# A change to a kernel

A Trainium2 kernel in raw Bass. Each change is traced through the code before it is run; then its result is given, and at the end why.

## The inputs

From the reference program:

~~~python
kernel_name = 'mk_metaformer_d1_conv_nhwc256_r2_c9ecb4'
~~~

The reference program's inputs, by name, type and shape:

~~~text
x: float32 [16, 32, 32, 128]
L0_conv_w1: float32 [1, 1, 128, 32]
L0_conv_b1: float32 [1, 1, 1, 32]
L0_conv_w2: float32 [3, 3, 128, 32]
L0_conv_b2: float32 [1, 1, 1, 32]
L0_conv_w3: float32 [1, 1, 128, 1]
L0_conv_b3: float32 [1, 1, 1, 1]
L0_ffn_W_gat: float32 [128, 16]
L0_ffn_att_src: float32 [4, 4]
L0_ffn_att_dst: float32 [4, 4]
L0_ffn_b_gat: float32 [16]
L0_ffn_ln_gamma: float32 [16]
L0_ffn_ln_beta: float32 [16]
L0_ffn_W1: float32 [4, 128, 256]
L0_ffn_b1: float32 [4, 256]
L0_ffn_W2: float32 [4, 256, 128]
L0_ffn_b2: float32 [4, 128]
L0_ffn_edge_index: int32 [2, 524288]
~~~

## The kernel

This version passes the check below. Parts that the changes do not touch are left out, as marked.

~~~python
from contextlib import ExitStack
from itertools import chain, islice
import concourse.bass as bass
from concourse import mybir
F32, I32, BF16 = mybir.dt.float32, mybir.dt.int32, mybir.dt.bfloat16
ALU, ACT, AX = mybir.AluOpType, mybir.ActivationFunctionType, mybir.AxisListType
P = 128
N_IMG, IMG_H, IMG_W, C = 16, 32, 32, 128
M = N_IMG * IMG_H * IMG_W
E = 524288
HEADS, EXPERTS = 4, 4
HE = HEADS * EXPERTS
HID = 2 * C
GROUPS, IMGS = 4, 4
TILES = IMGS * IMG_H * IMG_W // P
CHUNK = 512
CHUNKS = TILES * P // CHUNK
TPC = CHUNK // P
PADH, PADW = IMG_H + 2, IMG_W + 2
QUAD = 32
TAPS = [(dy, dx) for dy in range(3) for dx in range(3)]
FFN_CHUNKS = M // CHUNK
ROW = E // P
LISTS = 2
LROW = ROW // LISTS
LIST = E // LISTS
SRC_BITS = 14
KEY_BIAS = 512
REAL_END, VALID_END = M, 2 * M
BLOCKS = LROW // P
LEVELS = 7
BANK_T = 4
EVACS = BLOCKS // BANK_T
STRIDE = 64
PIVOTS = LROW // STRIDE
SHARE = 8
SPAN = 3
WINDOW = SPAN * STRIDE
GROUPS_OF_NODES = 2 * P // SHARE
WIN_COLS = 8
WIN_BUFS, PAIR_J = 2, 2
PIV_BATCH = 4
PIV_BATCHES = PIVOTS // PIV_BATCH
WIN_BATCHES = GROUPS_OF_NODES // WIN_COLS
RUN = 64
WIDTH = HEADS + HE
COLS = 8
TRIPS = LROW // (2 * COLS)
PER_TRIP = 2 * COLS * P
MID_TRIPS = 20
EARLY_TRIPS = 31
MIDDLE = EARLY_TRIPS + 1
SPREAD_TRIPS = 33
ALL_TRIPS = MIDDLE + SPREAD_TRIPS
PAY_BLOCKS = LISTS * TRIPS * 2
PAY_ROWS = (PAY_BLOCKS + 2 * ALL_TRIPS) * COLS * P
SLOTS = 24
NODES = 4
NODE_GROUPS = P // NODES
RING = 4
SUPERS = NODE_GROUPS // RING
WIDE = RING * NODES
TERMS = SLOTS + 1
PASSES = LISTS * NODE_GROUPS
NEG = -1e30
STEPS = [(23, 3), (44, 8), (44, 8), (44, 8)]
AHEAD, BETWEEN, AFTER_SWAPS, COUNTING = 12, 1, 1, 2
FIRST_CHUNKS = AHEAD + BETWEEN + AFTER_SWAPS + COUNTING
ROUND_MAGIC = 12582912.0
def trips_before(n):
    return MIDDLE + (SPREAD_TRIPS * (n + 1) >> 5)
def issued_before(n):
    ahead = lambda i: min(ALL_TRIPS, trips_before(i) + 1) if i >= 0 else MIDDLE
    return ahead(n) - ahead(n - 1)
def key_bits_as_float(j):
    import numpy as np
    return float(np.array((j + KEY_BIAS) << SRC_BITS, np.int32).view(np.float32))
def program(nc, x, w1, b1, w2, b2, w3, b3, w_gat, att_src, att_dst, b_gat, ln_gamma, ln_beta,
            ffn_w1, ffn_b1, ffn_w2, ffn_b2, edge_index, out):
    ctx = ExitStack()
    with ctx:
        def sb(name, shape, dt=F32):
            return ctx.enter_context(nc.sbuf_tensor(name, shape, dt))
        def ps(name, shape, dt=F32):
            return ctx.enter_context(nc.psum_tensor(name, shape, dt))
        def sem(name):
            return ctx.enter_context(nc.semaphore(name))
        def bc(ap, axis, shape):
            return ap.unsqueeze(axis).to_broadcast(shape)
        x1_dram = nc.dram_tensor("x1_dram", [M, C], F32).ap()
        node_dram = nc.dram_tensor("node_dram", [M, WIDTH], F32).ap()
        adst_dram = nc.dram_tensor("adst_dram", [M, HEADS], F32).ap()
        keys_dram = [nc.dram_tensor(f"keys_dram{a}", [LIST + WINDOW], F32).ap() for a in range(LISTS)]
        ye_dram = nc.dram_tensor("ye_dram", [FFN_CHUNKS, P, TPC * CHUNK], F32).ap()
        payload = nc.dram_tensor("payload", [PAY_ROWS, WIDTH], F32).ap()
        KA, KB, KC = sb("KA", [P, ROW]), sb("KB", [P, ROW]), sb("KC", [P, ROW])
        XT = sb("XT", [P, M])
        XG = sb("XG", [P, TILES * C])
        ARENA_A = sb("ARENA_A", [P, IMGS * PADH * PADW])
        ARENA_D = sb("ARENA_D", [P, IMGS * PADH * PADW])
        ARENA_Y = sb("ARENA_Y", [P, 4 * CHUNK])
        x_tiles = XG[:, :].rearrange("p (t c) -> p t c", c=C)
        A1 = ARENA_A[:, :].rearrange("p (i a b) -> p i a b", i=IMGS, b=PADW)
        Y = [ARENA_Y[:, i * CHUNK:(i + 1) * CHUNK].rearrange("p (t c) -> p t c", c=C) for i in range(2)]
        YT = [ARENA_Y[:, (2 + i) * CHUNK:(3 + i) * CHUNK] for i in range(2)]
        HH = ARENA_A[:, 0:8 * CHUNK].rearrange("p (m n) -> p m n", n=CHUNK)
        YE = [ARENA_D[:, h * 2048:(h + 1) * 2048].rearrange("p (t n) -> p t n", n=CHUNK) for h in range(2)]
        zeros = XT[:, (GROUPS - 1) * TILES * P:(GROUPS - 1) * TILES * P + P * WIDTH]
        node_rows = XG[:, 0:P * WIDTH].rearrange("p (l f) -> p l f", f=WIDTH)
        def node4(arena, at):
            return arena[:, at:at + P * HEADS].rearrange("p (l g) -> p l g", g=HEADS)
        a_dst, run_max, denom = (node4(XG, P * WIDTH + i * P * HEADS) for i in range(3))
        agg = ARENA_Y[:, 0:P * HE].rearrange("p (l f) -> p l f", f=HE)
        tmp16 = KA[:, 0:P * HE].rearrange("p (l f) -> p l f", f=HE)
        tmp_a, tmp_b = node4(KA, P * HE), node4(KA, P * HE + P * HEADS)
        slot_rows = [k[:, at:at + NODES * TERMS * WIDTH].rearrange("p (c k w) -> p c k w", c=NODES, w=WIDTH)
                     for k, at in ((KA, 0), (KC, 320))]
        tail_x = [XG[:, k * CHUNK:(k + 1) * CHUNK].rearrange("p (t c) -> p t c", c=C) for k in range(RING)]
        ye_in = [XT[:, k * TPC * CHUNK:(k + 1) * TPC * CHUNK] for k in range(RING)]
        work = KB[:, LROW:]
        e_buf = work[:, 0:NODES * TERMS * HEADS]
        exps = e_buf.rearrange("p (c k g) -> p c k g", c=NODES, g=HEADS)
        unused = work[:, 400:400 + NODES * SLOTS].rearrange("p (c k) -> p c k", k=SLOTS)
        g4 = [work[:, 496 + WIDE * i:496 + WIDE * (i + 1)] for i in range(3)]
        den_g, score_g, weight_g, gate_g = (work[:, 544 + 4 * WIDE * i:544 + 4 * WIDE * (i + 1)].rearrange(
            "p (c x) -> p c x", c=WIDE) for i in range(4))
        agg_g, sq_g, greater, equal = (work[:, 800 + HE * WIDE * i:800 + HE * WIDE * (i + 1)].rearrange(
            "p (c f) -> p c f", c=WIDE) for i in range(4))
        starts = ARENA_D[:, 4096:4096 + LISTS * 2 * (P + 1)].rearrange("p (g l) -> p g l", l=P + 1)
        degree = KA[:, 3072:3072 + LISTS * 2 * P].rearrange("p (g l) -> p g l", l=P)
        win_f = KC[:, 320:320 + 2 * P]
        windows = [XG[:, i * WIN_COLS * WINDOW:(i + 1) * WIN_COLS * WINDOW].rearrange("p (c w) -> p c w", w=WINDOW)
                   for i in range(WIN_BUFS)]
        below = KA[:, 0:PAIR_J * WIN_COLS * WINDOW // 2].bitcast(BF16).rearrange(
            "p (j c w) -> p j c w", j=PAIR_J, w=WINDOW)
        hots = [k[:, at:at + PIV_BATCH * 192].bitcast(BF16) for k, at in ((KC, 1216), (XG, 3072))]
        hot_hi = [k[:, 0:PIV_BATCH * 2 * P].rearrange("p (t n) -> p t n", n=2 * P) for k in hots]
        hot_lo = [k[:, PIV_BATCH * 2 * P:].rearrange("p (t n) -> p t n", n=P) for k in hots]
        win_at = KC[:, 832:832 + GROUPS_OF_NODES]
        found = KC[:, 896:896 + WIN_COLS * SHARE].rearrange("p (c j) -> p c j", j=SHARE)
        end_keys = KC[0:1, 1024:1024 + WINDOW]
        ident, ones = sb("ident", [P, P]), sb("ones", [P, P])
        before = sb("before", [P, P])
        signs, part_i = sb("signs", [P, 9]), sb("part_i", [P, 1], I32)
        sign_bits = sb("sign_bits", [P, 8], I32)
        cw1, cw1_blocks = sb("cw1", [P, QUAD]), sb("cw1_blocks", [QUAD, 4, QUAD])
        comp, comp_d = (KC[0:QUAD, i * 1024:i * 1024 + 4 * (P + 4)].rearrange("p (i n) -> p i n", i=4) for i in range(2))
        w3_row, rec_a, rec_b = (KC[:, 2048 + i * P:2048 + (i + 1) * P] for i in range(3))
        E1, e1_bias = sb("E1", [P, P]), sb("e1_bias", [P, 1])
        cw2, cb2 = sb("cw2", [P, 9, QUAD]), sb("cb2", [P, 1])
        w3_col, b3_in = sb("w3_col", [P, 1]), sb("b3_in", [1, P])
        T3, b3_row = sb("T3", [P, P]), sb("b3_row", [1, P])
        node_w = sb("node_w", [P, 2 * HEADS + HE])
        att, att_w = sb("att", [P, 2, HE]), sb("att_w", [P, 2, HE])
        W1, b1c = sb("W1", [P, EXPERTS, HID]), sb("b1c", [P, 8])
        W2, b2r = sb("W2", [P, 8, C]), sb("b2r", [1, EXPERTS * C])
        bn, mean_var = sb("bn", [P, TILES, 6]), sb("mean_var", [P, TILES, 2])
        rstd, rstd1, shift, std = (sb(n, [P, TILES]) for n in ("rstd", "rstd1", "shift", "std"))
        node_out = sb("node_out", [P, TILES, 2 * HEADS + HE])
        key_counts, key_totals = sb("key_counts", [P, 2 * LISTS]), sb("key_totals", [P, 2 * LISTS])
        counts_f, counts_i = sb("counts_f", [1, 8]), sb("counts_i", [1, 8], I32)
        iota_i, iota_f = sb("iota_i", [P, 2 * P], I32), sb("iota_f", [P, 2 * P])
        piv_i, piv_f = sb("piv_i", [P, 3, PIVOTS], I32), sb("piv_f", [P, 2, PIVOTS])
        hist = sb("hist", [P, 2, P])
        counted = hist[:, :, :].rearrange("p g l -> p (g l)")
        cum = KC[:, 576:576 + 2 * P].rearrange("p (g l) -> p g l", l=P)
        hist_tot, hist_off = sb("hist_tot", [P, 2]), sb("hist_off", [P, 2])
        win_i, thresholds = sb("win_i", [P, 2 * P], I32), sb("thresholds", [P, 2 * P])
        last_degree, max_deg = sb("last_degree", [P, P]), sb("max_deg", [P, 1])
        src_buf = [sb(f"src_buf{h}", [P, COLS], I32) for h in range(2)]
        row_buf = [[KC[:, at + h * COLS * WIDTH:at + (h + 1) * COLS * WIDTH].rearrange("p (t f) -> p t f", f=WIDTH)
                    for h in range(2)] for at in (0, 2400, 2720)]
        last_row = sb("last_row", [P, WIDTH])
        slot_iota = sb("slot_iota", [P, SLOTS])
        starts_t, ends_t, degree_t = (sb(n, [P, P]) for n in ("starts_t", "ends_t", "degree_t"))
        starts_x, ends_x = (sb(n, [P, LISTS * P]) for n in ("starts_x", "ends_x"))
        slot_idx = sb("slot_idx", [P, P], I32)
        slot_left = sb("slot_left", [P, NODES])
        extra_idx = sb("extra_idx", [P, NODES], I32)
        short_f, short_i = sb("short_f", [1, NODE_GROUPS]), sb("short_i", [1, NODE_GROUPS], I32)
        lower_i, lower = sb("lower_i", [P, 2, HE], I32), sb("lower", [P, HE])
        gat_par = sb("gat_par", [P, 3, HE])
        beat = sb("beat", [P, P])
        TA = [ps(f"TA{i}", [P, CHUNK]) for i in range(2)]
        MB = [ps(f"MB{i}", [P, CHUNK]) for i in range(2)]
        Z = ps("Z", [P, 2, CHUNK])
        hidden_out = ps("hidden_out", [P, 2, CHUNK])
        PF = [hidden_out[:, i, :] for i in range(2)]
        H = MB[0][:, 0:2 * P].rearrange("p (g l) -> p g l", l=P)
        PO = MB[1]
        def conv_out(i):
            return hidden_out if i % 2 else Z
        names = """weights_in consts edges_in x_in comp_pe comp_dve
            var_ready std_ready norm_ready y_ready xres_ready yt_ready yt_out step1_ready a1_out
            conv_stage rewritten relu_out step3_ready x1_ready node_ready node_out_done node_stored x1_stored
            zeros_stored hid_ready hid_out exp_ready exp_out
            dve_chain counted totals_ready trips_ready
            rows_sorted keys_transposed keys_evacuated keys_stored sources_ready
            hot_ready hist_done hist_tot_ready offsets_ready spread_ready spread_t window_rounds_ready
            starts_ready end_keys_ready end_keys_stored
            boundary_ready max_deg_ready max_deg_t rounds_ready
            extra_idx_ready extra_e_ready extra_e_exp extra_chain
            gpsimd_turns nodes_in init_args init_exps vector_turns sync_turns
            degree_ready starts_turned catch_up_ready slot_idx_ready e_ready e_exp
            score_var score_std logits_ready logits_exp init_done""".split()
        S = {n: sem(n) for n in names}
        extra_gathered = [sem(f"extra_gathered{t}") for t in range(NODES)]
        swap_ready, swapped = ([sem(f"{n}{a}") for a in range(LISTS)] for n in ("swap_ready", "swapped"))
        src_copied, rows_gathered, rows_stored = (
            [[sem(f"{n}{a}{h}") for h in range(2)] for a in range(3)]
            for n in ("src_copied", "rows_gathered", "rows_stored"))
        slots_gathered, slots_used, ye_stored = (
            [sem(f"{n}{h}") for h in range(2)] for n in ("slots_gathered", "slots_used", "ye_stored"))
        tail_in, tail_done, tail_out = ([sem(f"{n}{k}") for k in range(RING)]
                                        for n in ("tail_in", "tail_done", "tail_out"))
        win_in = [[sem(f"win_in{a}{b}") for b in range(WIN_BATCHES)] for a in range(LISTS)]
        win_idx_ready, windows_counted, window_chain = (
            [sem(f"{n}{a}") for a in range(LISTS)] for n in ("win_idx_ready", "windows_counted", "window_chain"))
        block = ctx.enter_context(nc.Block())
        x_groups = x.rearrange("b h w c -> (b h w) c").rearrange("(g t p) c -> g p t c", t=TILES, p=P)
        x1_groups = x1_dram.rearrange("(g t p) c -> g p t c", t=TILES, p=P)
        x1_chunks = x1_dram.rearrange("(s t p) c -> s p t c", t=TPC, p=P)
        out_chunks = out.rearrange("b h w c -> (b h w) c").rearrange("(s t p) c -> s p t c", t=TPC, p=P)
        node_groups = node_dram.rearrange("(g t p) c -> g p t c", t=TILES, p=P)
        adst_groups = adst_dram.rearrange("(g t p) c -> g p t c", t=TILES, p=P)
        listed = payload[0:LISTS * LIST + SLOTS]
        payload_cols = payload.rearrange("(c q t) f -> c q t f", t=COLS, q=P)
        key_windows = [keys.rearrange("(r w) -> r w", w=STRIDE) for keys in keys_dram]
        half = lambda k, a: k[:, a * LROW:(a + 1) * LROW]
        key_cols = [half(KA, a).rearrange("p (c q t) -> p c t q", q=P, t=COLS) for a in range(LISTS)]
        keys_t = [half(KB, a).rearrange("q (p j) -> q j p", j=BLOCKS) for a in range(LISTS)]
        by_head = lambda ap: ap.rearrange("p l (g x) -> p l g x", g=HEADS)
        N_WEIGHTS = 24
        NORMS = GROUPS * 2 * CHUNKS
        def extra_list_trips(eng):
            eng.wait_ge(S["trips_ready"], 1)
            return eng.value_load(counts_i[0:1, 0:1], min_val=1, max_val=TRIPS)
        def extra_list_steps(eng):
            eng.wait_ge(S["rounds_ready"], 1)
            return eng.value_load(counts_i[0:1, 4:5], min_val=1, max_val=PASSES * -(-LIST // SLOTS))
        def catch_up_trips(eng):
            eng.wait_ge(S["catch_up_ready"], 1)
            return eng.value_load(counts_i[0:1, 1:2], min_val=1, max_val=TRIPS)
        def window_rounds(eng, a):
            eng.wait_ge(S["window_rounds_ready"], a + 1)
            return eng.value_load(counts_i[0:1, 2 + a:3 + a], min_val=1, max_val=LIST // WINDOW + 1)
        def swap_quadrants(eng, a, turns=range(3)):
            for n in turns:
                dist = (1, 2, 1)[n]
                eng.wait_ge(swap_ready[a], n + 1)
                for q in range(4):
                    to, frm = QUAD * q, QUAD * (q ^ dist)
                    eng.dma_start(half(KB, a)[to:to + QUAD, :], half(KC if n == 1 else KA, a)[frm:frm + QUAD, :]
                                  ).then_inc(swapped[a], 16)
        def store_keys(eng, a):
            eng.wait_ge(S["rows_sorted"], a + 1)
            eng.dma_start(keys_dram[a][0:LIST].rearrange("(p f) -> p f", p=P), half(KA, a)
                          ).then_inc(S["keys_stored"], 16)
        @block.sync
        def _(sp):
            sp.dma_start(x_tiles, x_groups[0]).then_inc(S["x_in"], 16)
            edge_rows = edge_index.rearrange("a (p f) -> a p f", p=P)
            sp.dma_start(KA[:, :].bitcast(I32), edge_rows[0]).then_inc(S["edges_in"], 16)
            sp.dma_start(KB[:, :].bitcast(I32), edge_rows[1]).then_inc(S["edges_in"], 16)
            loads = [
                (cw1[:, :], w1.rearrange("a b c n -> (a b c) n")),
                (cw1_blocks[:, :, :], w1.rearrange("a b (j k) n -> k (a b j) n", k=QUAD)),
                (comp[:, 0, P:P + 1], b1.rearrange("a b c n -> n (a b c)")),
                (cw2[:, :, :], w2.rearrange("a b c n -> c (a b) n")),
            ] + [(cb2[QUAD * q:QUAD * (q + 1), :], b2.rearrange("a b c n -> n (a b c)")) for q in range(4)] + [
                (w3_row, w3.rearrange("a b c n -> (a b n) c").to_broadcast([P, P])),
                (w3_col[:, :], w3.rearrange("a b c n -> c (a b n)")),
                (b3_in[0:1, 0:1], b3.rearrange("a b c n -> (a b c) n")),
                (node_w[:, HEADS:HEADS + HE], w_gat),
                (att[:, 0, :], att_src.rearrange("a b -> (a b)").unsqueeze(0).to_broadcast([P, HE])),
                (att[:, 1, :], att_dst.rearrange("a b -> (a b)").unsqueeze(0).to_broadcast([P, HE])),
                (W1[:, :, :], ffn_w1.rearrange("e k n -> k e n")),
                (b1c[:, :], ffn_b1.rearrange("e (m p) -> p (e m)", p=P)),
                (W2[:, 0:4, :], ffn_w2[0:2].rearrange("e (k p) n -> p (e k) n", p=P)),
                (W2[:, 4:8, :], ffn_w2[2:4].rearrange("e (k p) n -> p (e k) n", p=P)),
                (b2r[:, 0:2 * C], ffn_b2[0:2].rearrange("e n -> (e n)").unsqueeze(0)),
                (b2r[:, 2 * C:], ffn_b2[2:4].rearrange("e n -> (e n)").unsqueeze(0)),
            ] + [(gat_par[:, i, :], a.unsqueeze(0).to_broadcast([P, HE]))
                 for i, a in enumerate((b_gat, ln_gamma, ln_beta))]
            for dst, src in loads:
                sp.dma_start(dst, src, allow_slow_non_contiguous=True).then_inc(S["weights_in"], 16)
            assert len(loads) == N_WEIGHTS - 1
            sp.wait_ge(S["consts"], 1)
            for a in range(LISTS):
                sp.dma_start(payload[a * LIST:(a + 1) * LIST].rearrange("(a p b) f -> p a (b f)", p=P, b=P),
                             bc(zeros, 1, [P, LIST // (P * P), P * WIDTH])).then_inc(S["zeros_stored"], 16)
            sp.dma_start(payload[LISTS * LIST:LISTS * LIST + SLOTS], zeros[0:SLOTS, 0:WIDTH]).then_inc(S["zeros_stored"], 16)
            for g in range(GROUPS):
                sp.wait_ge(S["x1_ready"], CHUNKS * (g + 1))
                sp.dma_start(x1_groups[g], x_tiles).then_inc(S["x1_stored"], 16)
                sp.wait_ge(S["node_out_done"], CHUNKS * (g + 1))
                sp.dma_start(node_groups[g], node_out[:, :, 0:WIDTH]).then_inc(S["node_stored"], 16)
                sp.dma_start(adst_groups[g], node_out[:, :, WIDTH:]).then_inc(S["node_stored"], 16)
                sp.wait_ge(S["x1_stored"], 16 * (g + 1))
                sp.wait_ge(S["y_ready"], 2 * CHUNKS * (g + 1))
                if g + 1 < GROUPS:
                    sp.dma_start(x_tiles, x_groups[g + 1]).then_inc(S["x_in"], 16)
            sp.wait_ge(S["zeros_stored"], 16 * (LISTS + 1))
            for a in (1, 2):
                for h in range(2):
                    sp.sem_inc(rows_stored[a][h], 16)
            def waited():
                sp.sem_inc(S["sync_turns"], 1)
            def store_rows(trip, beside=0):
                done = trip - (trip >= MIDDLE)
                for h in range(2):
                    sp.wait_ge(rows_gathered[0][h], (done + 1) * (16 * COLS))
                    sp.dma_start(payload_cols[beside + (trip * 2 + h)], row_buf[0][h][:, :, :]).then_inc(rows_stored[0][h], 16)
            def store_more_rows(a, i, first):
                for h in range(2):
                    sp.wait_ge(rows_gathered[a][h], (i + 1) * (16 * COLS))
                    waited()
                    sp.dma_start(payload_cols[((i + first) & (2 * TRIPS - 1)) * 2 + h], row_buf[a][h][:, :, :]
                                 ).then_inc(rows_stored[a][h], 16)
            sp.wait_ge(S["end_keys_ready"], 1)
            for a in range(LISTS):
                sp.dma_start(keys_dram[a][LIST:].unsqueeze(0), end_keys
                             ).then_inc(S["end_keys_stored"], 16)
            store_keys(sp, 0)
            for trip in range(EARLY_TRIPS):
                store_rows(trip)
            with sp.Fori(0, extra_list_trips(sp)) as i:
                store_more_rows(1, i, TRIPS)
            with sp.Fori(0, catch_up_trips(sp)) as i:
                store_more_rows(2, i, EARLY_TRIPS)
            beside = sp.value_load(counts_i[0:1, 5:6], min_val=0, max_val=PAY_BLOCKS)
            trips = iter(range(MIDDLE, ALL_TRIPS))
            for n in range(NODE_GROUPS):
                sg, k = n // RING, n % RING
                for trip in islice(trips, issued_before(n)):
                    store_rows(trip, beside)
                if k == RING - 2:
                    if sg == 0:
                        sp.wait_ge(S["init_done"], 1)
                        sp.wait_ge(S["hid_ready"], 8 * FIRST_CHUNKS)
                    for j in range(RING):
                        if sg:
                            sp.wait_ge(tail_out[j], sg * 16)
                        sp.wait_ge(ye_stored[j % 2], sg * (8 * RING) + 16 * (j // 2 + 1))
                        sp.dma_start(tail_x[j], x1_chunks[sg * RING + j]).then_inc(tail_in[j], 16)
                        sp.dma_start(ye_in[j], ye_dram[sg * RING + j]).then_inc(tail_in[j], 16)
            for h in range(2):
                sp.wait_ge(rows_stored[0][h], (ALL_TRIPS - 1) * 16)
        @block.gpsimd
        def _(pool):
            pool.memset(zeros, 0.0).then_inc(S["consts"], 1)
            pool.memset(ident[:, :], 0.0).then_inc(S["consts"], 1)
            pool.memset(before[:, :], 1.0).then_inc(S["consts"], 1)
            pool.wait_ge(S["consts"], 3)
            pool.affine_select(out=ident[:, :], in_=ident[:, :], compare_op=ALU.not_equal, fill=1.0,
                               base=0, pattern=[[-1, P]], channel_multiplier=1).then_inc(S["consts"], 1)
            pool.affine_select(out=before[:, :], in_=before[:, :], compare_op=ALU.is_gt, fill=0.0,
                               base=0, pattern=[[1, P]], channel_multiplier=-1).then_inc(S["consts"], 1)
            pool.memset(ones[:, :], 1.0).then_inc(S["consts"], 1)
            pool.iota(part_i[:, :], [[0, 1]], 0, 1).then_inc(S["consts"], 1)
            pool.iota(iota_i[:, :], [[1, 2 * P]], 0, 0).then_inc(S["consts"], 1)
            pool.iota(win_i[:, :], [[M, 2], [1, P]], KEY_BIAS, P).then_inc(S["consts"], 1)
            pool.memset(ARENA_A[:, :], 0.0).then_inc(S["consts"], 1)
            swap_quadrants(pool, 0)
            def settled(eng):
                eng.sem_inc(S["gpsimd_turns"], 1)
            def gather_rows(trip):
                done = trip - (trip >= MIDDLE)
                for h in range(2):
                    if done:
                        pool.wait_ge(rows_stored[0][h], done * 16)
                    for t in range(COLS):
                        col = (2 * trip + h) * COLS + t
                        pool.indirect_dma_start(
                            row_buf[0][h][:, t, :], None, node_dram,
                            bass.IndirectOffsetOnAxis(ap=KB[:, col:col + 1].bitcast(I32), axis=0)
                        ).then_inc(rows_gathered[0][h], 16)
            def gather_more_rows(a, i, first):
                for h in range(2):
                    col = pool.snap(((i + first) & (2 * TRIPS - 1)) * (2 * COLS) + h * COLS)
                    pool.wait_ge(rows_stored[a][h], 16 + i * 16)
                    settled(pool)
                    pool.tensor_copy(src_buf[h][:, :], KB[:, bass.ds(col, COLS)].bitcast(I32)
                                     ).then_inc(src_copied[a][h], 1)
                    pool.wait_ge(src_copied[a][h], i + 1)
                    settled(pool)
                    for t in range(COLS):
                        pool.indirect_dma_start(
                            row_buf[a][h][:, t, :], None, node_dram,
                            bass.IndirectOffsetOnAxis(ap=src_buf[h][:, t:t + 1], axis=0)
                        ).then_inc(rows_gathered[a][h], 16)
            def gather_windows(a):
                pool.wait_ge(S["end_keys_stored"], 16 * LISTS)
                pool.wait_ge(S["keys_stored"], 16 * (a + 1))
                with pool.Fori(0, window_rounds(pool, a)) as r:
                    pool.wait_ge(win_idx_ready[a], r + 1)
                    for b in range(WIN_BATCHES):
                        pool.wait_ge(windows_counted[a], r * WIN_BATCHES + b + 1)
                        settled(pool)
                        for k in range(WIN_COLS):
                            col = b * WIN_COLS + k
                            pool.indirect_dma_start(
                                windows[b % WIN_BUFS][:, k, :], None, key_windows[a],
                                bass.IndirectOffsetOnAxis(ap=win_i[:, col:col + 1], axis=0)).then_inc(win_in[a][b], 16)
            pool.wait_ge(S["sources_ready"], 1)
            pool.wait_ge(S["node_stored"], 32 * GROUPS)
            for trip in range(MID_TRIPS):
                gather_rows(trip)
            for a in range(LISTS):
                gather_windows(a)
            for trip in range(MID_TRIPS, EARLY_TRIPS):
                gather_rows(trip)
            pool.wait_ge(S["sources_ready"], 2)
            list_trips = extra_list_trips(pool)
            with pool.Fori(0, list_trips) as i:
                gather_more_rows(1, i, TRIPS)
            for h in range(2):
                pool.wait_ge(rows_gathered[1][h], list_trips * (16 * COLS))
            settled(pool)
            late_trips = catch_up_trips(pool)
            with pool.Fori(0, late_trips) as i:
                gather_more_rows(2, i, EARLY_TRIPS)
            for a, count in ((1, list_trips), (2, late_trips)):
                for h in range(2):
                    pool.wait_ge(rows_stored[a][h], 16 + count * 16)
            settled(pool)
            for h in range(2):
                pool.wait_ge(rows_stored[0][h], EARLY_TRIPS * 16)
            with pool.Fori(0, extra_list_steps(pool)) as i:
                pool.wait_ge(S["extra_idx_ready"], i + 1)
                settled(pool)
                for t in range(NODES):
                    pool.indirect_dma_start(
                        slot_rows[0][:, t, 0:SLOTS, :].rearrange("p k w -> p (k w)"), None, listed,
                        bass.IndirectOffsetOnAxis(ap=extra_idx[:, t:t + 1], axis=0)).then_inc(extra_gathered[t], 16)
            pool.wait_ge(S["slot_idx_ready"], 1)
            trips = iter(range(MIDDLE, ALL_TRIPS))
            for n in range(NODE_GROUPS):
                h = n % 2
                for trip in islice(trips, issued_before(n)):
                    gather_rows(trip)
                for i in range(2):
                    pool.wait_ge(rows_stored[0][i], 16 * (trips_before(n) - 1))
                if n >= 2:
                    pool.wait_ge(slots_used[h], n // 2)
                else:
                    pool.wait_ge(S["init_done"], 1)
                for t in range(NODES):
                    at = n * NODES + t
                    pool.indirect_dma_start(
                        slot_rows[h][:, t, 0:SLOTS, :].rearrange("p k w -> p (k w)"), None, listed,
                        bass.IndirectOffsetOnAxis(ap=slot_idx[:, at:at + 1], axis=0)).then_inc(slots_gathered[h], 16)
        @block.tensor
        def _(pe):
            pe.wait_ge(S["consts"], 10)
            pe.wait_ge(S["weights_in"], 16 * (N_WEIGHTS - 1))
            pe.transpose(TA[0][0:QUAD, 0:P], cw1[:, :], ident[:, :]).then_inc(S["comp_pe"], 1)
            for i in range(3):
                pe.wait_ge(S["comp_dve"], 2 + 2 * i)
                pe.matmul(TA[1][0:QUAD, 0:P + 1], cw1_blocks[:, i, :], comp_d[:, i, 0:P + 1],
                          start=True, stop=True).then_inc(S["comp_pe"], 1)
            pe.wait_ge(S["comp_dve"], 7)
            for i in range(4):
                last = pe.transpose(MB[0][:, QUAD * i:QUAD * (i + 1)], comp[:, i, 0:P], ident[0:QUAD, 0:QUAD])
            last.then_inc(S["comp_pe"], 1)
            pe.wait_ge(S["comp_dve"], 8)
            def norm_step1(g):
                for k in range(CHUNKS + 1):
                    n, j = g * 2 * CHUNKS + k, g * CHUNKS + k - 1
                    if k < CHUNKS:
                        transpose_chunk(n)
                    if k >= 1:
                        pe.wait_ge(S["yt_out"], n)
                        if k >= 3:
                            pe.wait_ge(S["a1_out"], j - 1)
                        elif g:
                            pe.wait_ge(S["node_out_done"], g * CHUNKS)
                        pe.matmul(MB[j % 2][:, :], E1[:, :], YT[(n - 1) % 2], start=True, stop=True
                                  ).then_inc(S["step1_ready"], 1)
            def norm_nodes(g):
                for k in range(CHUNKS + 1):
                    n, j = g * 2 * CHUNKS + CHUNKS + k, g * CHUNKS + k - 1
                    if k < CHUNKS:
                        transpose_chunk(n)
                    if k >= 1:
                        pe.wait_ge(S["yt_out"], n)
                        if k >= 3:
                            pe.wait_ge(S["node_out_done"], j - 1)
                        else:
                            pe.wait_ge(S["x1_ready"], (g + 1) * CHUNKS)
                        for t in range(TPC):
                            tok = (j * TPC + t) * P
                            last = pe.matmul(MB[j % 2][:, t * P:t * P + 2 * HEADS + HE], XT[:, tok:tok + P],
                                             node_w[:, :], start=True, stop=True)
                        last.then_inc(S["node_ready"], 1)
            def transpose_chunk(n):
                pe.wait_ge(S["y_ready"], n + 1)
                if n >= 2:
                    pe.wait_ge(S["yt_out"], n - 1)
                for t in range(TPC):
                    last = pe.transpose(TA[n % 2][:, t * P:(t + 1) * P], Y[n % 2][:, t, :], ident[:, :])
                last.then_inc(S["yt_ready"], 1)
            def convolution(g):
                for i in range(4):
                    if i == 0:
                        pe.wait_ge(S["a1_out"], CHUNKS * (g + 1))
                        if g:
                            pe.wait_ge(S["relu_out"], g * 16 - 4)
                    else:
                        pe.wait_ge(S["rewritten"], g * 12 + 4 * i)
                        if i >= 2:
                            pe.wait_ge(S["relu_out"], g * 16 + 4 * (i - 1))
                        elif g:
                            pe.wait_ge(S["relu_out"], g * 16)
                    for half in range(2):
                        for t, (dy, dx) in enumerate(TAPS):
                            y0 = half * (IMG_H // 2) + dy
                            for q in range(IMGS):
                                last = pe.matmul(conv_out(i)[QUAD * q:QUAD * (q + 1), half, :], cw2[:, t, :],
                                                 A1[:, q, y0:y0 + IMG_H // 2, dx:dx + IMG_W],
                                                 start=t == 0, stop=True, skip_group_check=True)
                    last.then_inc(S["conv_stage"], 1)
            def step3(g):
                pe.wait_ge(S["relu_out"], g * 16 + 16)
                for c in range(CHUNKS):
                    j = g * CHUNKS + c
                    if c >= 2:
                        pe.wait_ge(S["x1_ready"], j - 1)
                    for t in range(TPC):
                        tok = (j * TPC + t) * P
                        pe.matmul(MB[j % 2][:, t * P:(t + 1) * P], XT[:, tok:tok + P], T3[:, :],
                                  start=True, stop=False, skip_group_check=True)
                        last = pe.matmul(MB[j % 2][:, t * P:(t + 1) * P], ones[0:1, :], b3_row[:, :],
                                         start=False, stop=True, skip_group_check=True)
                    last.then_inc(S["step3_ready"], 1)
            for g in range(GROUPS):
                norm_step1(g)
                convolution(g)
                step3(g)
                norm_nodes(g)
            pe.wait_ge(S["counted"], 1)
            pe.wait_ge(S["node_out_done"], CHUNKS * GROUPS)
            pe.matmul(MB[0][:, 0:2 * LISTS], ones[:, :], key_counts[:, :], start=True, stop=True
                      ).then_inc(S["totals_ready"], 1)
            def experts(n):
                for m in range(8):
                    pe.wait_ge(S["hid_out"], n * 8 + m + 1)
                    pe.matmul(PF[m % 2][:, :], W1[:, m // 2, (m % 2) * P:(m % 2) * P + P],
                              XT[:, n * CHUNK:(n + 1) * CHUNK], start=True, stop=True).then_inc(S["hid_ready"], 1)
                pe.wait_ge(S["hid_out"], n * 8 + 10)
# ... lines 551 to 559 left out
            for a in range(LISTS):
                pe.wait_ge(S["rows_sorted"], a + 1)
                for n in range(a * EVACS, (a + 1) * EVACS):
                    if n >= 2:
                        pe.wait_ge(S["keys_evacuated"], n - 1)
                    for q in range(BANK_T):
                        j = BANK_T * n + q
                        last = pe.transpose(TA[n % 2][:, q * P:(q + 1) * P], key_cols[j // BLOCKS][:, (j % BLOCKS) // COLS, j % COLS, :], ident[:, :])
                    last.then_inc(S["keys_transposed"], 1)
                if a == 0:
# ... lines 570 to 605 left out
        def _(act):
            act.wait_ge(S["consts"], 10)
            def norm_chunk(n, k):
                if n >= 2:
                    act.wait_ge(S["yt_ready"], n - 1)
                for t in range(TPC):
                    tt = TPC * k + t
                    last = act.activation(Y[n % 2][:, t, :], x_tiles[:, tt, :], ACT.Identity,
                                          scale=rstd[:, tt:tt + 1], bias=shift[:, tt:tt + 1])
                last.then_inc(S["y_ready"], 1)
# ... lines 616 to 659 left out
            def roots(n):
                act.wait_ge(S["var_ready"], n + 1)
                act.activation(std[:, :], std[:, :], ACT.Sqrt).then_inc(S["std_ready"], 1)
# ... lines 663 to 682 left out
            def hidden(n):
                for m in range(8):
                    act.wait_ge(S["hid_ready"], n * 8 + m + 1)
                    act.activation(HH[:, m, :], PF[m % 2][:, :], ACT.Gelu, bias=b1c[:, m:m + 1]
                                   ).then_inc(S["hid_out"], 1)
            def outputs(n):
                if n >= 2:
                    act.wait_ge(ye_stored[n % 2], 16 * (n // 2))
                for t in range(TPC):
                    act.wait_ge(S["exp_ready"], n * TPC + t + 1)
                    act.activation(YE[n % 2][:, t, :], Z[:, t % 2, :], ACT.Copy).then_inc(S["exp_out"], 1)
                act.wait_ge(S["exp_out"], 2 + (n + 1) * TPC)
                act.dma_start(ye_dram[n], YE[n % 2].rearrange("p t n -> p (t n)")).then_inc(ye_stored[n % 2], 16)
            def evacuate_keys(a):
                for n in range(a * EVACS, (a + 1) * EVACS):
                    act.wait_ge(S["keys_transposed"], n + 1)
                    k = BANK_T * (n % EVACS)
                    act.activation(keys_t[a][:, k:k + BANK_T, :], TA[n % 2][:, :].rearrange("p (q c) -> p q c", c=P),
                                   ACT.Copy).then_inc(S["keys_evacuated"], 1)
            chunks = iter(range(FFN_CHUNKS))
            def feed_forward(count):
                for n in islice(chunks, count):
                    hidden(n)
                    outputs(n)
# ... lines 707 to 720 left out
            act.dma_start(a_dst, adst_dram.rearrange("(l p) f -> p l f", p=P)).then_inc(S["nodes_in"], 16)
            act.dma_start(last_row[:, :], node_dram[M - 1:M, :].to_broadcast([P, WIDTH])).then_inc(S["nodes_in"], 16)
            act.wait_ge(S["init_args"], 1)
            act.activation(tmp_a, tmp_a, ACT.Exp)
# ... lines 725 to 728 left out
            def store_results(sg):
                for k in range(RING):
                    act.wait_ge(tail_done[k], sg + 1)
                    act.dma_start(out_chunks[sg * RING + k], tail_x[k]).then_inc(tail_out[k], 16)
            def attention(n):
                act.wait_ge(S["e_ready"], n + 1)
                act.activation(e_buf, e_buf, ACT.Exp).then_inc(S["e_exp"], 1)
# ... lines 736 to 755 left out
        def _(dve):
            links = [0]
            def link(ins):
                links[0] += 1
                ins.then_inc(S["dve_chain"], 1)
                dve.wait_ge(S["dve_chain"], links[0])
# ... lines 762 to 764 left out
            def normalise(n, eps):
                for t in range(TILES):
                    last = dve.bn_aggr(mean_var[:, t, :], bn[:, t, :])
                link(last)
                ts(std[:, :], mean_var[:, :, 1], eps, None, ALU.add).then_inc(S["var_ready"], 1)
                dve.wait_ge(S["std_ready"], n + 1)
                link(dve.reciprocal(rstd[:, :], std[:, :]))
                link(ts(rstd1[:, :], rstd[:, :], 1.0, None, ALU.add))
                link(tt(shift[:, :], mean_var[:, :, 0], rstd[:, :], ALU.mult))
                ts(shift[:, :], shift[:, :], -1.0, None, ALU.mult).then_inc(S["norm_ready"], 1)
            def token_stats(g):
                dve.wait_ge(S["x_in"], 16 * (g + 1))
                for t in range(TILES):
                    last = dve.bn_stats(bn[:, t, :], x_tiles[:, t, :])
                link(last)
                if g:
                    dve.wait_ge(S["y_ready"], 2 * CHUNKS * g)
                normalise(2 * g, 1e-6)
# ... lines 783 to 812 left out
            def make_keys():
                A, B, Cc = KA[:, :], KB[:, :], KC[:, :]
                Ai, Bi, Ci = A.bitcast(I32), B.bitcast(I32), Cc.bitcast(I32)
                for m in range(8):
# ... lines 817 to 833 left out
            def totals():
                dve.wait_ge(S["totals_ready"], 1)
                link(cp(key_totals[:, :], MB[0][:, 0:2 * LISTS]))
                n = counts_f[0:1, 0:1]
                link(ts(n, key_totals[0:1, 2:3], 1.0 / PER_TRIP, 0.5 - 0.5 / PER_TRIP, ALU.mult, ALU.add))
                link(ts(n, n, ROUND_MAGIC, None, ALU.add))
                link(ts(n, n, -ROUND_MAGIC, 1.0, ALU.add, ALU.max))
                cp(counts_i[0:1, 0:1], n).then_inc(S["trips_ready"], 1)
            def exchange(src, dst, run, stride, n=LROW):
                if 2 * run <= n:
                    def part(b, d, h):
                        return b.rearrange("p (b d g h j) -> p b d g h j", d=2, g=run // (2 * stride), h=2,
                                           j=stride)[:, :, d, :, h, :]
                    turns = (0, 1)
                else:
                    def part(b, d, h):
                        return b.rearrange("p (g h j) -> p g h j", h=2, j=stride)[:, :, h, :]
# ... lines 851 to 855 left out
            def split_keys():
                a, b = KA[:, :], KC[:, :]
                run = 2
                while run <= RUN:
# ... lines 860 to 877 left out
            def row_steps(keys, other):
                a, b = keys, other
                stride = LROW // 2
                while stride:
                    exchange(a, b, 2 * LROW, stride)
                    a, b = b, a
                    stride //= 2
                    yield
            def quadrant_step(which, keys, frm, copy):
                swaps[which] += 1
                dve.sem_inc(swap_ready[which], 1)
                yield
                dve.wait_ge(swapped[which], 64 * swaps[which])
                link(stt(keys, copy, -1.0, frm, ALU.mult, ALU.min))
            def sort_keys(which):
                keys, copy, other = (half(k, which) for k in (KA, KB, KC))
                def times_sign(col, frm=keys):
                    link(ts(keys, frm, signs[:, col:col + 1], None, ALU.mult))
                a, b = keys, other
                run = RUN
                while run < LROW:
                    stride = run // 2
                    while stride:
# ... lines 901 to 907 left out
                for m in range(1, LEVELS + 1):
# ... lines 909 to 923 left out
                    for s in range(min(m, 5) - 1, -1, -1):
                        exchange(a, b, (1 << m) if m < 5 else LROW, 1 << s)
                        a, b = b, a
                        yield
# ... lines 928 to 938 left out
            def sort_steps(n, a=0):
                for _ in range(n):
                    next(sorting[a], None)
# ... lines 942 to 944 left out
            for g in range(GROUPS):
# ... lines 946 to 948 left out
                for c in range(CHUNKS):
                    j = g * CHUNKS + c
                    dve.wait_ge(S["step3_ready"], j + 1)
                    dve.wait_ge(S["xres_ready"], j + 1)
                    flat = XG[:, c * CHUNK:(c + 1) * CHUNK]
                    tt(flat, flat, MB[j % 2][:, :], ALU.add).then_inc(S["x1_ready"], 1)
                    dve.wait_ge(S["x1_ready"], j + 1)
# ... lines 956 to 965 left out
            def sources(a):
                dve.wait_ge(S["keys_evacuated"], (a + 1) * EVACS)
                k = half(KB, a).bitcast(I32)
                ts(k, k, (1 << SRC_BITS) - 1, None, ALU.bitwise_and).then_inc(S["sources_ready"], 1)
            def find_starts(a):
# ... lines 971 to 1010 left out
                link(dve.memset(counted, 0.0))
                dve.sem_inc(windows_counted[a], WIN_BUFS)
                WINDOW_OPS = WIN_BATCHES * (2 * SHARE // PAIR_J + 1) + 2
                with dve.Fori(0, window_rounds(dve, a)) as r:
                    done = [0]
                    def window_link(ins):
                        done[0] += 1
                        ins.then_inc(window_chain[a], 1)
                        dve.wait_ge(window_chain[a], r * WINDOW_OPS + done[0])
                    for b in range(WIN_BATCHES):
                        dve.wait_ge(win_in[a][b], (r + 1) * (16 * WIN_COLS))
                        cols = slice(WIN_COLS * SHARE * b, WIN_COLS * SHARE * (b + 1))
                        shape = [P, PAIR_J, WIN_COLS, WINDOW]
                        for j in range(0, SHARE, PAIR_J):
                            limits = shared(thresholds[:, cols])[:, :, j:j + PAIR_J].rearrange("p c j -> p j c")
                            window_link(tt(below, bc(windows[b % WIN_BUFS], 1, shape), bc(limits, 3, shape), ALU.is_lt))
                            window_link(red(found[:, :, j:j + PAIR_J].rearrange("p c j -> p j c"), below, AX.X, ALU.add))
                        dve.sem_inc(windows_counted[a], 1)
                        window_link(tt(shared(counted[:, cols]), shared(counted[:, cols]), found, ALU.add))
# ... lines 1030 to 1120 left out
            def waits_done():
                dve.sem_inc(S["vector_turns"], 1)
            by_slot = [P, NODES, SLOTS, HEADS]
            split = lambda ap: ap.rearrange("p c k (g x) -> p (c k) g x", g=HEADS)
            def scores(rows, cols, then, settle=lambda: None):
                e = exps[:, :, 0:SLOTS, :]
                ts(exps[:, :, SLOTS, :], run_max[:, cols, :], 0.0, None, ALU.add)
                ts(rows[:, :, SLOTS, HEADS:], agg[:, cols, :], 0.0, None, ALU.add)
                then(tt(e, rows[:, :, 0:SLOTS, 0:HEADS], bc(a_dst[:, cols, :], 2, by_slot), ALU.add))
                then(stt(e, e, 0.2, e, ALU.mult, ALU.max))
                then(stt(e, bc(unused, 3, by_slot), NEG, e, ALU.mult, ALU.add))
                settle()
                then(red(run_max[:, cols, :], exps.rearrange("p c k g -> p c g k"), AX.X, ALU.max))
                return tt(exps, exps, bc(run_max[:, cols, :], 2, [P, NODES, TERMS, HEADS]), ALU.subtract)
            def sums(rows, cols, then, settle=lambda: None):
                so_far = exps[:, :, SLOTS, :]
                then(tt(split(rows[:, :, :, HEADS:]), split(rows[:, :, :, HEADS:]),
                        bc(exps.rearrange("p c k g -> p (c k) g"), 3, [P, NODES * TERMS, HEADS, EXPERTS]), ALU.mult))
                then(tt(so_far, so_far, denom[:, cols, :], ALU.mult))
                settle()
                red(denom[:, cols, :], exps.rearrange("p c k g -> p c g k"), AX.X, ALU.add)
                return red(agg[:, cols, :], rows[:, :, :, HEADS:].rearrange("p c k f -> p c f k"), AX.X, ALU.add)
            EXTRA_OPS = 10
            with dve.Fori(0, extra_list_steps(dve)) as i:
                done = [0]
                def extra_link(ins):
                    done[0] += 1
                    ins.then_inc(S["extra_chain"], 1)
                    dve.wait_ge(S["extra_chain"], i * EXTRA_OPS + done[0])
# ... lines 1150 to 1223 left out
_INS = ['x', 'L0_conv_w1', 'L0_conv_b1', 'L0_conv_w2', 'L0_conv_b2', 'L0_conv_w3', 'L0_conv_b3', 'L0_ffn_W_gat',
        'L0_ffn_att_src', 'L0_ffn_att_dst', 'L0_ffn_b_gat', 'L0_ffn_ln_gamma', 'L0_ffn_ln_beta', 'L0_ffn_W1',
        'L0_ffn_b1', 'L0_ffn_W2', 'L0_ffn_b2', 'L0_ffn_edge_index']
def kernel(**inputs):
# ... lines 1228 to 1233 left out
    for name in _INS:
        a = _np.ascontiguousarray(inputs[name])
        arrays[f"in_{name}_dram"] = a
        args.append(nc.dram_tensor(f"in_{name}_dram", a.shape, _mybir.dt.from_np(a.dtype), kind="ExternalInput").ap())
    out = nc.dram_tensor("out_dram", (16, 32, 32, 128), _mybir.dt.float32, kind="ExternalOutput").ap()
# ... lines 1239 to 1242 left out
~~~

## The check

Each version is built for the chip and then run in the instruction-level simulator with its race detector on. The run must end, and the outputs must be finite and agree with the reference within bounds. A version can fail by a data race, a semaphore race, a deadlock, NaN or inf, wrong values, a read of memory that it has not written, or a refusal by the build. The simulator fills memory that was never written with NaN and refuses most reads of bytes that still belong to an earlier tile. The race detector takes semaphore waits and drains, with what follows from them, as order. Queue order serves between TensorE's matmuls and transposes, except in the row-tile case below; on another engine it does not order a compute instruction's write after an earlier compute instruction's read, whatever the distance. It also counts as data races, when nothing orders them, two engines on one PSUM bank and 32-partition quadrant, reads included; two matmuls from different row tiles of one tiling mode into one bank and quadrant; and two Pool instructions in which different Q7 cores both read or both write the same 16 partitions, the cores being counted from each operand's start partition. A wait on an engine's compute instruction covers its earlier compute instructions. Most reads of SBUF or PSUM bytes last written under another tensor's name are refused, padding included.

## Change 1, to the kernel above

~~~diff
--- before.py
+++ after.py
@@ -38,7 +38,7 @@
 WINDOW = SPAN * STRIDE
 GROUPS_OF_NODES = 2 * P // SHARE
 WIN_COLS = 8
-WIN_BUFS, PAIR_J = 2, 2
+WIN_BUFS, PAIR_J = 4, 2
 PIV_BATCH = 4
 PIV_BATCHES = PIVOTS // PIV_BATCH
 WIN_BATCHES = GROUPS_OF_NODES // WIN_COLS
@@ -47,7 +47,8 @@
 COLS = 8
 TRIPS = LROW // (2 * COLS)
 PER_TRIP = 2 * COLS * P
-MID_TRIPS = 20
+FIRST_TRIPS = 20
+MID_TRIPS = 27
 EARLY_TRIPS = 31
 MIDDLE = EARLY_TRIPS + 1
 SPREAD_TRIPS = 33
@@ -129,8 +130,8 @@
         starts = ARENA_D[:, 4096:4096 + LISTS * 2 * (P + 1)].rearrange("p (g l) -> p g l", l=P + 1)
         degree = KA[:, 3072:3072 + LISTS * 2 * P].rearrange("p (g l) -> p g l", l=P)
         win_f = KC[:, 320:320 + 2 * P]
-        windows = [XG[:, i * WIN_COLS * WINDOW:(i + 1) * WIN_COLS * WINDOW].rearrange("p (c w) -> p c w", w=WINDOW)
-                   for i in range(WIN_BUFS)]
+        windows = [k[:, at:at + WIN_COLS * WINDOW].rearrange("p (c w) -> p c w", w=WINDOW)
+                   for k, at in ((XG, 0), (XG, WIN_COLS * WINDOW), (ARENA_Y, 0), (KC, LROW))]
         below = KA[:, 0:PAIR_J * WIN_COLS * WINDOW // 2].bitcast(BF16).rearrange(
             "p (j c w) -> p j c w", j=PAIR_J, w=WINDOW)
         hots = [k[:, at:at + PIV_BATCH * 192].bitcast(BF16) for k, at in ((KC, 1216), (XG, 3072))]
@@ -404,10 +405,12 @@
                                 bass.IndirectOffsetOnAxis(ap=win_i[:, col:col + 1], axis=0)).then_inc(win_in[a][b], 16)
             pool.wait_ge(S["sources_ready"], 1)
             pool.wait_ge(S["node_stored"], 32 * GROUPS)
-            for trip in range(MID_TRIPS):
+            for trip in range(FIRST_TRIPS):
                 gather_rows(trip)
-            for a in range(LISTS):
-                gather_windows(a)
+            gather_windows(0)
+            for trip in range(FIRST_TRIPS, MID_TRIPS):
+                gather_rows(trip)
+            gather_windows(1)
             for trip in range(MID_TRIPS, EARLY_TRIPS):
                 gather_rows(trip)
             pool.wait_ge(S["sources_ready"], 2)
~~~

### Trace

1. The diff, hunk by hunk.
- `WIN_BUFS` goes 2 to 4. It sizes the index `b % WIN_BUFS` and the credit `dve.sem_inc(windows_counted[a], WIN_BUFS)`.
- `FIRST_TRIPS = 20` is new and `MID_TRIPS` goes 20 to 27.
- `windows` becomes four views: XG 0:1536, XG 1536:3072, ARENA_Y 0:1536, KC 2048:3584.
- Pool order becomes rows 0..19, windows(0), rows 20..26, windows(1), rows 27..30.

2. Shapes. WINDOW = 3*64 = 192 and WIN_COLS = 8, so one buffer is 1536 fp32 columns. KC has ROW = 4096 columns, so 2048+1536 = 3584 fits. ARENA_Y has 2048 columns, so 1536 fits. Nothing is allocated, so there is no space question. Each view splits into `(c w)` exactly, and `windows[..][:, k, :]` is a contiguous run of 192. The operands stay in SBUF, legal for the gather and for the VectorE compare.

3. Credits. GROUPS_OF_NODES = 2*128/8 = 32, so WIN_BATCHES = 4 and each batch owns one buffer. Pool waits `windows_counted[a] >= r*4+b+1`. With a credit of 4, round 0 needs 1, 2, 3, 4, all met at once. Round 1 batch 0 needs 5, which is the credit plus the increment after batch 0 of round 0. That increment follows the `window_link` after the last compare of that batch, so the buffer has been read. Round 1 batch 3 needs 8, after batch 3 is counted. Reuse is exact, with neither deadlock nor early overwrite within one list.

4. Could list 1's first gathers meet list 0's last reads? The credit for `windows_counted[1]` is given by a later DVE `sem_inc`. It stands behind list 0's window loop, whose links wait for every compare. This is ordered.

5. Do the semaphores stay well formed? `win_in[a][b]` has one semaphore per list and batch, and DVE waits `(r+1)*128`. Eight gathers of 16 make 128. Batch b of round r+1 is issued only after batch b of round r was counted, so full counts are seen. WINDOW_OPS is 4*(8+1)+2 and does not depend on WIN_BUFS.

6. Row trips. `gather_rows` is called with trips 0..30 in unchanged order, and the SP still runs `store_rows` over 31 trips. For trip 20, Pool waits `rows_stored[0][h] >= 320`, which SP supplies without any window event. Rows 20..26 use KC 0:320, disjoint from all four windows. Does putting seven trips before windows(1) close a cycle? DVE waits for `win_in[1]` and Pool waits for SP, whose store needs only `rows_gathered`. SP in turn needs earlier `end_keys_ready` and `keys_stored`, both before windows(0). No cycle appears.

7. XG 0:3072 is unchanged. It ends where the second `hots` buffer begins, at 3072.

8. ARENA_Y 0:1536 covers Y[0], Y[1] and YT[0]. Their last readers are the TensorE transposes and `norm_step1` matmuls. Pool has waited `node_stored >= 128`, which follows `node_out_done` for all groups and the node matmuls before that. Earlier use is closed. Later, `agg` occupies ARENA_Y 0:2048. Its initialisation goes with `node_rows` in XG, which the windows already shared, though those lines are left out.

9. KC 2048:3584 before the windows. `w3_row`, `rec_a` and `rec_b` belong to setup. `half(KC, 1)` is scratch for sorting list 1. Is that sort over when windows(0) lands? On PE both lists are transposed in one loop over `rows_sorted`, with only an `if a == 0` branch between; the DVE order is left out. Finishing both sorts first fits, but it cannot be confirmed from the print.

10. KC 2048:3584 after the windows. `row_buf` stands at KC 0, 2400 and 2720, each set 320 wide. So `row_buf[1]` is 2400:2720 and `row_buf[2]` is 2720:3040, both wholly inside `windows[3]`. Before the change the windows did not touch KC.

11. What orders `row_buf[1]` writes after the last batch-3 window of list 1? In a one-round run, Pool passes `windows_counted[1] >= 4` on the initial credit alone and issues eight gathers into KC 2048:3584. Pool never waits on `win_in`. It then runs rows 27..30, which wait only on `rows_stored[0]`. Next come `sources_ready >= 2` and `trips_ready >= 1`. In `gather_more_rows(1, 0, TRIPS)` the waits are `rows_stored[1][h] >= 16`, met by SP's initial `sem_inc`, and `src_copied[1][h]`, which is Pool's own copy.

12. Testing each as a closer. `trips_ready` comes from `totals()`, fed by a TensorE matmul issued before the experts, with no tie to windows. `rows_stored[0]` follows row gathers, not the window compares. The Trainium skill's DMA page says two DMAs through the same engine are not ordered, and that only the full completion semaphore orders them, so issue order on the Pool queue does not help. What remains is `sources_ready` at 2, raised by `sources(1)`. That function waits only for `keys_evacuated >= 32`, and its instruction needs no result of `find_starts(1)`.

13. Its place in the DVE program is left out. If it comes before the window loop of list 1, the wait says nothing about the count. The natural order, masking a list's sources before finding its starts, puts it there. Then the row gather writes KC 2400:2720 while `tt(below, ...)` may be reading batch 3. If it comes after `find_starts(1)`, the window loop's last links close the overlap.

14. `row_buf[2]` at 2720 has `catch_up_ready` in front, whose producer is unseen, so it adds no certain fault.

15. Weighing. Batch credits, trips, shapes and ARENA_Y hold. The exposed place is the new KC window over `row_buf[1]`: no printed wait places Pool's later row gathers after the last batch-3 read, though the unseen position of `sources(1)` could. The forecast is a data race on KC 2400:2720, with real doubt left by the missing lines.

Verdict before the run: it fails with a data race (chance of passing: 42 in 100).

### Result

The version failed with a data race.

~~~text
RaceCondition: Single-core race (core 0)
READ(KC) without proper synchronization with prior op WRITE(KC) that updates rows_gathered10 to 16, but this READ only waited on rows_gathered10 >= 0. The prior op is SDMA packets on SWDGE queue 0 (qPoolDynamic) engines 0,1,2,3,4,5,6,7,8,9,10,11,12,13,14,15 (#572 on engine 0).
Prior Instruction I-2889 :  PL DMACopy out=[dt.float32@KC_set+2400:[[4096, 128], [1, 20]]] in=[dt.float32@node_dram_set:[[20, 16384], [1, 20]], dt.int32@src_buf0_set:[[8, 128], [1, 1]], R[Pool_last_index_2887]] queue=qPoolDynamic mode=Copy oob_is_err=True cce_op=AluOpType.bypass single_packet=False ant_dge_precooked=False  update:S[rows_gathered10]+=16
Current Instruction I-14099 : DVE TensorTensor wait:S[win_in13]>=R[DVE_tmp_13980] out=[dt.bfloat16@KA_set:[[8192, 128], [1, 3072]]] in=[dt.float32@KC_set+2048:[[4096, 128], [0, 2], [1, 1536]], dt.float32@thresholds_set+192:[[256, 128], [1, 2], [8, 8], [0, 192]]] op=AluOpType.is_lt  update:S[window_chain1]++1
Prior Instruction Traceback:
  File
~~~

## Trying a fix

Steps 10, 11 and 13 found it: `row_buf[1][0]`, KC 2400, was written under `rows_gathered10` while DVE read `windows[3]`, KC 2048:3584, after `win_in13`. Pool needs list 1's final `windows_counted[1]` before it reuses those columns; one such wait covers both late row buffers.

~~~diff
--- before.py
+++ after.py
@@ -394,5 +394,6 @@
                 pool.wait_ge(S["end_keys_stored"], 16 * LISTS)
                 pool.wait_ge(S["keys_stored"], 16 * (a + 1))
-                with pool.Fori(0, window_rounds(pool, a)) as r:
+                rounds = window_rounds(pool, a)
+                with pool.Fori(0, rounds) as r:
                     pool.wait_ge(win_idx_ready[a], r + 1)
                     for b in range(WIN_BATCHES):
@@ -404,4 +405,5 @@
                                 windows[b % WIN_BUFS][:, k, :], None, key_windows[a],
                                 bass.IndirectOffsetOnAxis(ap=win_i[:, col:col + 1], axis=0)).then_inc(win_in[a][b], 16)
+                return rounds
             pool.wait_ge(S["sources_ready"], 1)
             pool.wait_ge(S["node_stored"], 32 * GROUPS)
@@ -411,8 +413,10 @@
             for trip in range(FIRST_TRIPS, MID_TRIPS):
                 gather_rows(trip)
-            gather_windows(1)
+            last_rounds = gather_windows(1)
             for trip in range(MID_TRIPS, EARLY_TRIPS):
                 gather_rows(trip)
             pool.wait_ge(S["sources_ready"], 2)
+            pool.wait_ge(windows_counted[1], last_rounds * WIN_BATCHES + WIN_BUFS)
+            settled(pool)
             list_trips = extra_list_trips(pool)
             with pool.Fori(0, list_trips) as i:
~~~

DVE gives `WIN_BUFS` credits and `WIN_BATCHES` increments per round, so the total is reached only after every list 1 window was filled and compared. All gathers it needs are already issued, hence no printed cycle. The new risks are the round count kept in a register across the row gathers, and a left-out DVE step that could need Pool's later trips or use `ARENA_Y` early. Both look less likely than a pass. Chance of passing: 82 in 100.

The patched version passed the check.

The run confirms that the patched version passes the check; it was not run on a chip. The patch cures the fault: all four window buffers stay, and the last count of list 1 is the one that batch 3 of its last round gives. It gives up the overlap of Pool's later row gathers with that counting. Moving `row_buf[1]` to KC 3584:3904 would also take it out of the window, but `row_buf[2]` at KC 2720:3040 would still lie in it, and left-out lines may use the new place.

## Why change 1 failed

The deciding rule, from the check and the code, is that a write and a read of the same bytes on different engines or queues need a semaphore between them. In the passing kernel the windows lay in XG 0:3072, away from all of KC, so Pool's row gathers needed no tie to the window counts. A chip would be harmed (not run): the compare could count node rows as keys.

The trace in hindsight. Steps 10 to 13 decided it.

Step 12 is false in "waits only for `keys_evacuated >= 32`". BLOCKS is 2048/128 = 16 and EVACS is 16/4 = 4, so `sources(1)` waits for 8.

Step 6 is false in "SP in turn needs earlier `end_keys_ready` and `keys_stored`". SP waits on `rows_sorted` in `store_keys` and itself increments `keys_stored`.

Neither changes the finding. Steps 8, 9, 13 and 14 leaned on left-out lines, and so did step 12 in "with no tie to windows", since the place of `totals()` in the DVE program is left out. The result settles steps 12 and 13 on this: neither `trips_ready` nor `sources_ready` placed the row gather after the window count. Whether `row_buf[2]` also raced stays open; the wait in the patched version stands before its gathers too. Step 9's doubt about the sort scratch is not what the message names, and the patched version passed with that window still in place.

To carry over. When a DMA landing buffer moves into a shared arena, list every other view of those columns. For each later writer find the semaphore wait that follows the last fill and the last read, and for each earlier user find the one that puts the first fill after it. A wait met by an initial credit alone says nothing of a fill or read that comes after the credit, and queue order between DMAs does not put a later write after an earlier write.
